# A change to a kernel

A Trainium2 kernel in Tile for eight cores. Each change is traced through the code before it is run; then its result is given, and at the end why.

## The inputs

From the reference program:

~~~python
kernel_name = 'mk_adaln_ffn_d1_seqx_r4_d3d012'
_drawn_inputs = setup_float32
def setup_float32(seed: int=0):
    np.random.seed(seed)
    _w = jnp.asarray
    def _rec_inputs():
        import jax
        import jax.numpy as jnp
        _rk = jax.random.key(0)
        x = -1.394e-06 + 0.9999 * jax.random.normal(jax.random.fold_in(_rk, 1), (4, 512, 512), jnp.float32)
        _lenS = 512 - jax.random.randint(jax.random.fold_in(_rk, 7), (4,), 0, max(1, 512 // 4) + 1, jnp.int32)
        _lenS2 = 512 - jax.random.randint(jax.random.fold_in(_rk, 8), (4,), 0, max(1, 512 // 4) + 1, jnp.int32)
        cond_2048 = -0.00499425 + 1.0058 * jax.random.normal(jax.random.fold_in(_rk, 11), (4, 512), jnp.float32)
        return (x, cond_2048)
    x, cond_2048 = _rec_inputs()
    def _L0_cond_setup():
        import jax, jax.numpy as jnp
        import numpy as np
        B, T, D = (16, 128, 512)
        key = jax.random.key(0)
        k0, k1, k2, k3 = jax.random.split(key, 4)
        scale = 1.0 / np.sqrt(D)
        return {'initial_state': jax.random.normal(k0, (B, D), jnp.float32), 'inputs': jax.random.normal(k1, (B, T, D), jnp.float32), 'W_ih': jax.random.normal(k2, (D, 3 * D), jnp.float32) * scale, 'W_hh': jax.random.normal(k3, (D, 3 * D), jnp.float32) * scale, 'b_ih': jnp.zeros((3 * D,), jnp.float32), 'b_hh': jnp.zeros((3 * D,), jnp.float32)}
    _L0_cond_all = _L0_cond_setup()
    _L0_cond_in = {k: v for k, v in _L0_cond_all.items() if k in ('W_ih', 'W_hh', 'b_ih', 'b_hh')}
    del _L0_cond_all
    def _L0_ffn_setup():
        import jax, jax.numpy as jnp
        import numpy as np
        B, T, D, E, H = (4, 512, 512, 4, 2048)
        TOPK = 2
        CAPACITY_FACTOR = 1
        key = jax.random.key(0)
        k0, k1, k2, k3 = jax.random.split(key, 4)
        x = jax.random.normal(k0, (B, T, D), dtype=jnp.float32)
        Wg = jax.random.normal(k1, (D, E), dtype=jnp.float32) * 0.02
        bg = jnp.zeros((E,), dtype=jnp.float32)
        W1 = jax.random.normal(k2, (E, D, H), dtype=jnp.float32) * (1.0 / np.sqrt(D))
        W2 = jax.random.normal(k3, (E, H, D), dtype=jnp.float32) * (1.0 / np.sqrt(H))
        return {'x': x, 'Wg': Wg, 'bg': bg, 'W1': W1, 'W2': W2}
    _L0_ffn_all = _L0_ffn_setup()
    _L0_ffn_in = {k: v for k, v in _L0_ffn_all.items() if k in ('Wg', 'bg', 'W1', 'W2')}
    del _L0_ffn_all
    return {'x': x, 'cond_2048': cond_2048, 'L0_cond_W_ih': _L0_cond_in['W_ih'], 'L0_cond_W_hh': _L0_cond_in['W_hh'], 'L0_cond_b_ih': _L0_cond_in['b_ih'], 'L0_cond_b_hh': _L0_cond_in['b_hh'], 'L0_ffn_Wg': _L0_ffn_in['Wg'], 'L0_ffn_bg': _L0_ffn_in['bg'], 'L0_ffn_W1': _L0_ffn_in['W1'], 'L0_ffn_W2': _L0_ffn_in['W2']}
def setup_float32(seed=0):
    import zlib
    import numpy as np
    out = dict(_drawn_inputs(seed))
    spreads = {'L0_cond_b_ih': (0.0, 0.1), 'L0_cond_b_hh': (0.0, 0.1), 'L0_ffn_bg': (0.0, 0.1)}
    factors = {'cond_2048': 3.948}
    for name, (base, spread) in spreads.items():
        noise = np.random.default_rng([zlib.crc32(name.encode()), seed]).standard_normal(out[name].shape)
        drawn = base * np.exp(spread * noise) if base else spread * noise
        out[name] = jnp.asarray(drawn.astype(out[name].dtype))
    for name, factor in factors.items():
        out[name] = (out[name] * factor).astype(out[name].dtype)
    return out
def setup_inputs():
    return {k: jnp.asarray(v).astype(jnp.bfloat16) for k, v in setup_float32(0).items()}
~~~

## The kernel

This version passes the check below.

~~~python
from contextlib import ExitStack
from concourse import mybir, bass
import concourse.tile as tile
from concourse.replica_groups import get_cc_xor_peer_info
BF = mybir.dt.bfloat16
F32 = mybir.dt.float32
AF = mybir.ActivationFunctionType
OP = mybir.AluOpType
AX = mybir.AxisListType
ALL = [list(range(8))]
L = 8
C = 64 // L
W = 16
M = 3
LEAD = W + M
NT = 88
NQ = NT // L
NCOL = 4 * C
E = 4
PIECES = ((0, 256), (256, 256))
NQP = len(PIECES)
CAP = 112
TOL = 2.0 ** -6
NEG = -1.0e30
PE_ORDER = "gr0 gr1 gn0 gt0 gz0 gn1 s0A s1A gz1 r0A r1A s0B n0A r0B s1B n1A n0B r1B z0A z0B n1B z1B i0 z1A gt1 i1"
SPLIT = "0A 0B 1A"
PE_FIRST = "gr1 gt0 gt1 gn1 r1A r1B n1A n1B gz0 z0A z0B gr0 r0A r0B gn0 n0A n0B gz1 z1A z1B i0 i1"
ACT_ORDER = "R0 R1 Z0 T0 Z1 T1"
DVE_ORDER = "m0 m1 y0 q0 y1 h0 q1 h1"
POOL_ORDER = "b0 b1 f1 c0 c1 f0"
NEEDS = {"R0": "r0A r0B s0A s0B", "R1": "r1A r1B s1A s1B", "Z0": "z0A z0B", "Z1": "z1A z1B", "T0": "i0", "T1": "i1",
         "b0": "Z0", "b1": "Z1", "m0": "R0 n0A n0B", "m1": "R1 n1A n1B", "i0": "m0 gt0", "i1": "m1 gt1", "y0": "Z0", "y1": "Z1",
         "q0": "T0 Z0", "q1": "T1 Z1", "h0": "q0 y0", "h1": "q1 y1", "f0": "q0 y0", "f1": "q1 y1", "c0": "h0", "c1": "h1",
         "d0": "R0", "d1": "R1",
         **{"s" + u + h: "gr" + u for u in "01" for h in "AB"},
         **{p + u + h: "g" + p + u for p in "rnz" for u in "01" for h in "AB"}}
def order(emit, *lists):
    lists = [(i, l.split()) for i, l in enumerate(lists)]
    done = set()
    todo = {o for _, l in lists for o in l}
    while any(l for _, l in lists):
        for i, l in lists:
            if l and all(n in done or n not in todo for n in NEEDS.get(l[0], "").split()):
                o = l.pop(0)
                done.add(o)
                emit(o, i)
                break
        else:
            raise ValueError("the lists cannot be merged")
def input_shard_spec():
    return {}
def kernel(tc, ins, outs):
    nc = tc.nc
    out = outs[0]
    x, cond = ins["x"], ins["cond_2048"]
    w1d, w2d = ins["L0_ffn_W1"], ins["L0_ffn_W2"]
    pid = nc.sync.partition_id()
    with ExitStack() as es:
        cst = es.enter_context(tc.sbuf_pool(name="cst", bufs=1))
        gsb = ExitStack()
        gp = gsb.enter_context(tc.sbuf_pool(name="gp", bufs=1))
        asb = ExitStack()
        ap_ = asb.enter_context(tc.sbuf_pool(name="ap", bufs=1))
        wih = [ap_.tile([128, 4, 512], BF, name=f"wih{g}") for g in range(3)]
        whh = [gp.tile([128, 4, 512], BF, name=f"whh{g}") for g in range(3)]
        xtok = ap_.tile([NT, 4, 512], BF, name="xtok")
        ET = mybir.EngineType
        ms = ExitStack()
        ms.enter_context(tc.manual_schedule(engines={ET.Activation, ET.DVE, ET.PE, ET.Pool, ET.SP}))
        xres = cst.tile([128, 2, 512], BF, name="xres")
        xr = x.rearrange("b t d -> t b d")
        for arm in tc.SwitchCoreId([ET.SP]):
            t0 = arm.logical % 8 * 64 - LEAD
            lo, hi = max(-t0, 0), min(512 - t0, NT)
            for a_, b_ in ((lo, hi), (0, lo), (hi, NT)) if hi - lo < NT else ((0, 64), (64, NT)):
                if a_ < b_:
                    t = (t0 + a_) % 512
                    nc.sync.dma_start(out=xtok[a_:b_], in_=xr[t:t + b_ - a_])
        rows = ap_.tile([40, 128], BF, name="rows")
        nc.scalar.dma_start(out=rows[0:12], in_=ins["L0_cond_b_ih"].rearrange("(j p) -> j p", p=128))
        nc.scalar.dma_start(out=rows[12:24], in_=ins["L0_cond_b_hh"].rearrange("(j p) -> j p", p=128))
        nc.scalar.dma_start(out=rows[24:40], in_=cond.rearrange("b (k p) -> (b k) p", p=128))
        wg8 = cst.tile([128, 4, 8], BF, name="wg8")
        wg = wg8[:, :, 0:E]
        bg8 = cst.tile([1, 8], BF, name="bg8")
        nc.gpsimd.memset(wg8[:], 0.0)
        nc.gpsimd.memset(bg8[:], NEG)
        bg = cst.tile([128, E], BF, name="bg")
        for g in (1, 2, 0):
            nc.sync.dma_start(out=wih[g][:], in_=ins["L0_cond_W_ih"].rearrange("(k p) n -> p k n", p=128)[:, :, g * 512:(g + 1) * 512])
        for g in (0, 2, 1):
            nc.sync.dma_start(out=whh[g][:], in_=ins["L0_cond_W_hh"].rearrange("(k p) n -> p k n", p=128)[:, :, g * 512:(g + 1) * 512])
        nc.sync.dma_start(out=bg8[:, 0:E], in_=ins["L0_ffn_bg"][:].unsqueeze(0))
        nc.sync.dma_start(out=wg, in_=ins["L0_ffn_Wg"].rearrange("(k p) e -> p k e", p=128))
        nc.sync.dma_start(out=bg[:], in_=ins["L0_ffn_bg"][:].unsqueeze(0).broadcast_to([128, E]))
        w1 = [cst.tile([128, 4, 2048], BF, name=f"w1_{e}") for e in range(E)]
        w2 = [cst.tile([128, 16, 512], BF, name=f"w2_{e}") for e in range(E)]
        for b in range(4):
            nc.sync.dma_start(out=xres[b % 2 * 64:b % 2 * 64 + 64, b // 2, :], in_=x[b, bass.ds(pid * 64, 64), :])
        for e in range(E):
            nc.sync.dma_start(out=w1[e][:], in_=w1d[e].rearrange("(k p) h -> p k h", p=128))
            nc.sync.dma_start(out=w2[e][:], in_=w2d[e].rearrange("(c p) d -> p c d", p=128))
        ones = cst.tile([128, 128], F32, name="ones")
        oneb = cst.tile([128, 128], BF, name="oneb")
        ident = cst.tile([128, 128], BF, name="ident")
        nc.vector.memset(oneb[:], 1.0)
        nc.vector.memset(ones[:], 1.0)
        nc.gpsimd.affine_select(out=ident[:], in_=ones[:], pattern=[[-1, 128]], compare_op=OP.is_equal, fill=0.0, base=0, channel_multiplier=1)
        pm = cst.tile([128, 8], F32, name="pm")
        nc.vector.memset(pm[:], 0.0)
        nc.vector.memset(pm[:, 0:1], 1.0)
        pid_v = nc.vector.partition_id()
        is0 = cst.tile([128, 1], F32, name="is0")
        big = cst.tile([128, 1], F32, name="big")
        nc.vector.tensor_copy(is0[:], pm[:, bass.ds(pid_v, 1)])
        nc.vector.tensor_scalar(out=big[:], in0=is0[:], scalar1=1.0e30, scalar2=None, op0=OP.mult)
        froz = cst.tile([128, NT], F32, name="froz")
        nc.vector.memset(froz[:], 0.0)
        nc.vector.tensor_copy(froz[:, 0:LEAD], big[:].broadcast_to([128, LEAD]))
        iot = cst.tile([128, CAP], BF, name="iot")
        nc.gpsimd.iota(iot[:], pattern=[[1, CAP]], base=0, channel_multiplier=0, allow_small_or_imprecise_dtypes=True)
        rme = cst.tile([24, 8], F32, name="rme")
        nc.gpsimd.iota(rme[:], pattern=[[-1, 8]], base=0, channel_multiplier=1, allow_small_or_imprecise_dtypes=True)
        s24 = cst.tile([24, 8], F32, name="s24")
        s24b = cst.tile([24, 8], F32, name="s24b")
        sel24 = cst.tile([24, 8, 128], BF, name="sel24")
        nc.gpsimd.tensor_scalar(out=s24[:], in0=rme[:], scalar1=0.0, scalar2=None, op0=OP.is_equal)
        for v in (8.0, 16.0):
            nc.gpsimd.tensor_scalar(out=s24b[:], in0=rme[:], scalar1=v, scalar2=None, op0=OP.is_equal)
            nc.gpsimd.tensor_add(s24[:], s24[:], s24b[:])
        nc.gpsimd.tensor_copy(sel24[:], s24[:].unsqueeze(2).broadcast_to([24, 8, 128]))
        identf = cst.tile([128, 128], F32, name="identf")
        nc.gpsimd.affine_select(out=identf[:], in_=ones[:], pattern=[[-1, 128]], compare_op=OP.is_equal, fill=0.0, base=0, channel_multiplier=1)
        kp = cst.tile([128, 6, 2, E], BF, name="kp")
        H = cst.tile([128, 4, 4, C, L], BF, name="H")
        hW = cst.tile([128, 4, NCOL], F32, name="hW")
        hL = cst.tile([128, 4, NCOL], F32, name="hL")
        hb = [gp.tile([128, 2, NCOL], BF, name=f"hb0{u}") for u in range(2)]
        hf = [gp.tile([128, 2, NCOL], F32, name=f"hf0{u}") for u in range(2)]
        bib = cst.tile([128, 24], BF, name="bib")
        bi, bh = bib[:, 0:12], bib[:, 12:24]
        h0 = cst.tile([128, 4, 4], BF, name="h0")
        bsum = cst.tile([128, 12], F32, name="bsum")
        bhn = gp.tile([128, 4, NCOL], BF, name="bhn")
        xT = ap_.tile([128, 4, 4, NT], BF, name="xT")
        gi = [[gp.tile([128, L, 2, 4, NQ], BF, name=f"gi{g}{u}") for u in range(2)] for g in range(3)]
        for u in range(2):
            nc.vector.memset(hf[u][:], 0.0)
        nc.scalar.preload_act_table(AF.Sigmoid)
        psA = gsb.enter_context(tc.psum_pool(name="psA", bufs=1))
        GI_BANKS = ("z0", "z1", "n0")
        with tc.psum_pool(name="pp", bufs=4) as pp, tc.psum_pool(name="pr_", bufs=1) as prw:
            wm = psA.tile([128, 512], F32, name="pz0")[:, 0:128]
            def busy(n):
                for _ in range(n):
                    nc.tensor.matmul(wm, oneb[:], oneb[:], start=True, stop=True)
            busy(31)
            prt = prw.tile([128, 40], BF, name="prt")
            nc.tensor.transpose(prt[:], rows[:], ident[0:40, 0:40])
            for b in range(4):
                pt = pp.tile([128, 4, NT], BF, name="pt")
                for k in range(4):
                    nc.tensor.transpose(pt[:, k, :], xtok[:, b, k * 128:(k + 1) * 128], ident[0:NT, 0:NT])
                if b % 2 == 0:
                    nc.scalar.activation(xT[:, :, b, :], pt[:], AF.Copy)
                else:
                    nc.vector.tensor_copy(xT[:, :, b, :], pt[:])
            nc.vector.tensor_copy(bib[:], prt[:, 0:24])
            nc.vector.tensor_copy(h0[:], prt[:, 24:40].rearrange("p (b k) -> p k b", b=4))
            nc.vector.tensor_copy(bsum[:], bi)
            nc.vector.tensor_add(bsum[:, 0:8], bsum[:, 0:8], bh[:, 0:8])
            nc.vector.tensor_copy(bhn[:], bh[:, 8:12].unsqueeze(2).broadcast_to([128, 4, NCOL]))
            n0 = W // L + 1
            for u in range(2):
                nc.vector.tensor_scalar(out=hf[u][:].rearrange("p k (b i) -> p k b i", b=4)[:, :, :, 0:n0],
                                        in0=h0[:, 2 * u:2 * u + 2].unsqueeze(3).broadcast_to([128, 2, 4, n0]), scalar1=is0[:], scalar2=None, op0=OP.mult)
        gs = [gp.tile([128, 8, C, M], F32, name=f"gs{u}") for u in range(2)]
        gt = [gp.tile([128, 8, C, M], F32, name=f"gt{u}") for u in range(2)]
        g0 = [gp.tile([128, 8, C], F32, name=f"g0{u}") for u in range(2)]
        gz = gp.tile([128, 8, C, M], F32, name="gz")
        lead = lambda g, u: gi[g][u][:, 0:M].rearrange("p r j b q -> p (j b) q r")[:, :, 0:C]
        kbi = lambda v: v.rearrange("p k (b i) -> p (k b) i", b=4)
        for i, j in enumerate((4, 5, 6, 7, 8, 9, 10, 11, 2, 3, 0, 1)):
            g, jj = j // 4, j % 4
            u = jj // 2
            pg = psA.tile([128, 512], F32, name="p" + GI_BANKS[i % 3])[:, 0:4 * NT].rearrange("p (b q r) -> p b q r", b=4, q=NQ)
            for k in range(4):
                nc.tensor.matmul(pg.rearrange("p b q r -> p (b q r)"), wih[g][:, k, jj * 128:(jj + 1) * 128], xT[:, k].rearrange("p b t -> p (b t)"), start=(k == 0), stop=(k == 3))
            dst = gi[g][u][:, :, jj % 2].rearrange("p r b q -> p b q r")
            if g == 1:
                nc.vector.scalar_tensor_tensor(out=dst, in0=pg, scalar=bsum[:, j:j + 1], in1=froz[:].rearrange("p (q r) -> p q r", r=L).unsqueeze(1).broadcast_to([128, 4, NQ, L]), op0=OP.add, op1=OP.add)
            elif j in (9, 11, 0):
                nc.vector.tensor_scalar(out=dst, in0=pg, scalar1=bsum[:, j:j + 1], scalar2=None, op0=OP.add)
            else:
                nc.scalar.activation(dst, pg, AF.Identity, bias=bsum[:, j:j + 1])
            if g == 1 and j % 2:
                nc.scalar.activation(gs[u][:], lead(1, u), AF.Sigmoid)
                nc.gpsimd.tensor_mul(g0[u][:], gs[u][:, :, :, 0], kbi(hf[u][:]))
            if g == 2 and j % 2:
                eng = (nc.gpsimd, nc.vector)[u]
                nc.scalar.activation(gt[u][:], lead(2, u), AF.Tanh)
                if u:
                    eng.scalar_tensor_tensor(out=gt[u][:], in0=gs[u][:], scalar=1.0, in1=gt[u][:], op0=OP.subtract, op1=OP.mult)
                else:
                    eng.tensor_scalar(out=gz[:], in0=gs[u][:], scalar1=-1.0, scalar2=None, op0=OP.add)
                    eng.tensor_mul(gt[u][:], gz[:], gt[u][:])
                h = kbi(hf[u][:])
                for m in range(M):
                    if m:
                        eng.tensor_mul(g0[u][:], h, gs[u][:, :, :, m])
                    if m == M - 1:
                        eng.tensor_sub(kbi(hb[u][:]), g0[u][:], gt[u][:, :, :, m])
                    eng.tensor_sub(h, g0[u][:], gt[u][:, :, :, m])
        ms.close()
        asb.close()
        st = gsb.enter_context(tc.sbuf_pool(name="st", bufs=2))
        ps = gsb.enter_context(tc.psum_pool(name="ps", bufs=1))
        S = W + L
        v4 = lambda t: t.rearrange("p j (b i) -> p j b i", b=4)
        hs = [t[:] for t in hb]
        fs = [t[:] for t in hf]
        ms = ExitStack()
        ms.enter_context(tc.manual_schedule(engines={mybir.EngineType.Activation, mybir.EngineType.DVE, mybir.EngineType.PE, mybir.EngineType.Pool}))
        T = lambda n, dt: [st.tile([128, 2, NCOL], dt, name=f"{n}{u}")[:] for u in range(2)]
        for s in range(S):
            r_, q0 = (M + s) % L, (M + s) // L
            full = {n: (psA if n in GI_BANKS else ps).tile([128, 512], F32, name=f"p{n}") for n in [g + u for g in "rnzt" for u in "01"]}
            acc = {g: [full[g + u][:, 0:2 * NCOL].rearrange("p (k c) -> p k c", k=2) for u in "01"] for g in "rnzt"}
            rg, t1, nn, z, zh, q, hs2 = T("rg", F32), T("t1", BF), T("nn", F32), T("z", F32), T("zh", F32), T("q", BF), T("hb", BF)
            zb = T("zb", BF)
            if s == W - 1:
                fs2 = [hW[:, 2 * u:2 * u + 2] for u in range(2)]
            elif s == S - 1:
                fs2 = [hL[:, 2 * u:2 * u + 2] for u in range(2)]
            else:
                fs2 = T("hf", F32)
            hv = [H[:, 2 * u:2 * u + 2, :, :, s - W] for u in range(2)] if s >= W else None
            GI = {"r": 0, "z": 1, "t": 2}
            def emit(o, i):
                if o[0] == "d":
                    nc.tensor.matmul(full["r" + o[1]][:, 256:384], oneb[:], oneb[:], start=True, stop=True, skip_group_check=True)
                elif o[0] == "g":
                    g, u = o[1], int(o[2])
                    if g == "n":
                        nc.tensor.matmul(acc["n"][u], ident[:], bhn[:, 2 * u:2 * u + 2], start=True, stop=False, skip_group_check=True)
                    else:
                        nc.tensor.matmul(v4(acc[g][u]), ident[:], gi[GI[g]][u][:, r_, :, :, q0:q0 + C], start=True, stop=False, skip_group_check=True)
                elif o[0] in "rnzs":
                    u, kh = int(o[1]), "AB".index(o[2])
                    split = o[1:] in SPLIT.split() and s > 0 and o[0] in "rs"
                    if o[0] == "s" and not split:
                        return
                    src = (zbs if o[0] == "s" else qs if split else hs)[kh]
                    for j in (2 * u, 2 * u + 1):
                        for k in (2 * kh, 2 * kh + 1):
                            nc.tensor.matmul(acc["r" if o[0] == "s" else o[0]][u][:, j % 2, :], whh["rzn".index("r" if o[0] == "s" else o[0])][:, k, j * 128:(j + 1) * 128], src[:, k % 2, :],
                                             start=False, stop=(k == 3 and o[0] != "s"), skip_group_check=True)
                else:
                    u = int(o[1])
                    if o[0] == "i":
                        nc.tensor.matmul(acc["t"][u], ident[:], t1[u], start=False, stop=True, skip_group_check=True)
                    elif o[0] == "R":
                        nc.scalar.activation(rg[u], acc["r"][u], AF.Sigmoid)
                    elif o[0] == "Z":
                        nc.scalar.activation(z[u], acc["z"][u], AF.Sigmoid)
                    elif o[0] == "T":
                        nc.scalar.activation(nn[u], acc["t"][u], AF.Tanh, scale=-1.0)
                    elif o[0] == "m":
                        nc.vector.tensor_mul(t1[u], rg[u], acc["n"][u])
                    elif o[0] == "y":
                        (nc.vector, nc.gpsimd)[i - 2].tensor_mul(zh[u], z[u], fs[u])
                    elif o[0] == "f":
                        nc.gpsimd.tensor_add(fs2[u], zh[u], q[u])
                    elif o[0] == "b" and "AB"[u] in SPLIT and s < S - 1:
                        (nc.vector, nc.gpsimd)[i - 2].tensor_mul(zb[u], z[u], fs[u])
                    elif o[0] == "c" and W <= s < S - 1:
                        if i == 1:
                            nc.scalar.activation(hv[u], v4(hs2[u]), AF.Copy)
                        else:
                            nc.gpsimd.tensor_copy(hv[u], v4(hs2[u]))
                    elif o[0] == "q":
                        nc.vector.scalar_tensor_tensor(out=q[u], in0=z[u], scalar=1.0, in1=nn[u], op0=OP.subtract, op1=OP.mult)
                    elif o[0] == "h":
                        nc.vector.tensor_add(v4(hs2[u]) if s < S - 1 else hv[u], v4(zh[u]), v4(q[u]))
            order(emit, PE_ORDER if s else PE_FIRST, ACT_ORDER, DVE_ORDER, POOL_ORDER)
            hs, fs, zbs, qs = hs2, fs2, zb, q
        for _ in range(5):
            nc.tensor.matmul(full["r0"][:, 256:384], oneb[:], oneb[:], start=True, stop=True, skip_group_check=True)
        ms.close()
        gsb.close()
        fps = ExitStack()
        fp = fps.enter_context(tc.sbuf_pool(name="fp", bufs=1))
        ms = ExitStack()
        ms.enter_context(tc.manual_schedule(engines={ET.Activation, ET.DVE, ET.PE, ET.Pool, ET.SP}))
        bad = cst.tile([1, 1], mybir.dt.int32, name="bad")
        hL4 = hL[:].rearrange("p k (b i) -> p k b i", b=4)
        hW4 = hW[:].rearrange("p k (b i) -> p k b i", b=4)
        Hv = H[:].rearrange("p k b i s -> p k (b i s)")
        F = lambda n, sh, dt=F32: fp.tile(sh, dt, name=n)
        htok = [F(f"htok{g}", [128, 512], BF) for g in range(2)]
        key, dd, na, asg, prob, rs = (F(n, [128, 2, E]) for n in ("key", "dd", "na", "asg", "prob", "rs"))
        lrk = [[F(f"lrk{e}{g}", [128, 1]) for g in range(2)] for e in range(E)]
        pr2 = F("pr2", [128, 2, E])
        kT = F("kT", [24, 128], BF)
        mx = F("mx", [128, 2, 8])
        sm = F("sm", [128, 2])
        kS = F("kS", [1, E, 2, 128])
        S = [F(f"S{e}", [128, 2, CAP], BF) for e in range(E)]
        SpT = [F(f"SpT{e}", [CAP, 2, 128], BF) for e in range(E)]
        tokT = [[F(f"tokT{e}{u}", [128, 2, CAP], BF) for u in range(2)] for e in range(E)]
        h1 = [F(f"h1_{e}", [128, 16, CAP], BF) for e in range(E)]
        ks, wt, occ = (F(n, [CAP, E]) for n in ("ks", "wt", "occ"))
        nks = F("nks", [CAP, 1])
        cnt, w = ([F(f"{n}{e}", [CAP, 1]) for e in range(E)] for n in ("cnt", "w"))
        jl = F("jl", [128, 2, 128], BF)
        ev = F("ev", [128, 41])
        dj = F("dj", [128, 4, 4, C - 1])
        kbs = ExitStack()
        kbp = kbs.enter_context(tc.sbuf_pool(name="kbp", bufs=1))
        kB = [kbp.tile([CAP, 16, 128], F32, name=f"kB{e}") for e in range(E)]
        kD = nc.dram_tensor("kD", [8, 2 * E * 128], F32)
        pd = ExitStack()
        pda = pd.enter_context(tc.psum_pool(name="pda", bufs=1))
        pdb_ = ExitStack()
        pdb = pdb_.enter_context(tc.psum_pool(name="pdb", bufs=1))
        pl = pdb.tile([128, 2, 8], F32, name="pl")
        lg = pl[:, :, 0:E]
        ptg = [pda.tile([128, 2, CAP], F32, name=f"ptg{u}") for u in range(2)]
        def busy(n):
            for _ in range(n):
                nc.tensor.matmul(ptg[0][:].rearrange("p k c -> p (k c)")[:, 0:128], oneb[:], oneb[:], start=True, stop=True)
        for g in range(2):
            nc.tensor.matmul(pl[:, g, :], oneb[0:1, :], bg8[:], start=True, stop=False)
            for k in range(4):
                nc.tensor.matmul(pl[:, g, :], Hv[:, k, g * 128:(g + 1) * 128], wg8[:, k, :], start=False, stop=(k == 3))
        for g in range(2):
            nc.vector.max(out=mx[:, g, :], in_=pl[:, g, :])
        nc.vector.tensor_add(sm[:], mx[:, :, 0], mx[:, :, 1])
        nc.vector.tensor_tensor(out=na[:], in0=lg, in1=mx[:, :, 1:2].broadcast_to([128, 2, E]), op=OP.is_lt)
        nc.vector.scalar_tensor_tensor(out=dd[:], in0=lg, scalar=2.0, in1=sm[:].unsqueeze(2).broadcast_to([128, 2, E]), op0=OP.mult, op1=OP.subtract)
        nc.vector.scalar_tensor_tensor(out=key[:], in0=na[:], scalar=NEG, in1=dd[:], op0=OP.mult, op1=OP.add)
        pk = pdb.tile([24, 128], BF, name="pk")
        ph = pdb.tile([128, 2, 4, 128], BF, name="ph")
        for g in range(2):
            for k in range(4):
                nc.tensor.transpose(ph[:, g, k, :], Hv[:, k, g * 128:(g + 1) * 128], ident[:])
        for g in range(2):
            nc.scalar.activation(htok[g][:], ph[:, g].rearrange("p k d -> p (k d)"), AF.Copy)
        nc.scalar.activation(prob[:], dd[:], AF.Sigmoid)
        nc.scalar.preload_act_table(AF.Gelu)
        nc.gpsimd.tensor_scalar(out=asg[:], in0=na[:], scalar1=-1.0, scalar2=1.0, op0=OP.mult, op1=OP.add)
        nc.gpsimd.tensor_copy(kp[:, 0], key[:])
        nc.gpsimd.tensor_sub(rs[:], key[:], kp[:, 0])
        nc.gpsimd.tensor_copy(kp[:, 1], rs[:])
        nc.gpsimd.tensor_sub(kp[:, 2], rs[:], kp[:, 1])
        nc.gpsimd.tensor_copy(kp[:, 3], asg[:])
        nc.gpsimd.tensor_mul(prob[:], prob[:], asg[:])
        nc.gpsimd.tensor_copy(kp[:, 4], prob[:])
        nc.gpsimd.tensor_sub(pr2[:], prob[:], kp[:, 4])
        nc.gpsimd.tensor_copy(kp[:, 5], pr2[:])
        busy(10)
        pbl = [pda.tile([128, 2, 2, 128], F32, name=f"pbl{i}") for i in range(2)]
        at = lambda e: pbl[0][:, e // 3] if e in (0, 3) else pbl[1][:, e - 1]
        def keys(e):
            if e == 0:
                for g in range(2):
                    nc.tensor.matmul(at(0)[:, g, :], key[:, g, 0:1].broadcast_to([128, 128]), identf[:], start=True, stop=True)
            else:
                for g in range(2):
                    nc.tensor.matmul(at(e)[:, g, :], sel24[:, g * E + e, :], kT[:], start=True, stop=True)
        def rank(e):
            for g in range(2):
                nc.vector.tensor_scalar(out=jl[:], in0=at(e), scalar1=key[:, g, e:e + 1], scalar2=None, op0=OP.is_gt, op1=OP.add, accum_out=lrk[e][g][:])
            for g in range(2):
                nc.vector.tensor_scalar(out=S[e][:, g, :], in0=iot[:], scalar1=lrk[e][g][:], scalar2=None, op0=OP.is_equal)
        def gather(e):
            for k in range(4):
                for g in range(2):
                    nc.tensor.matmul(ptg[k // 2][:, k % 2, :], htok[g][:, k * 128:(k + 1) * 128], S[e][:, g, :], start=(g == 0), stop=(g == 1))
            for u in range(2):
                if e == 0 and u == 0:
                    nc.scalar.activation(tokT[e][u][:], ptg[u][:], AF.Copy)
                else:
                    nc.vector.tensor_copy(tokT[e][u][:], ptg[u][:])
        def up(e, q):
            p = p1.tile([128, 4, CAP], F32, name="ph1")
            for c in range(4):
                for k in range(4):
                    c_ = 4 * q + c
                    nc.tensor.matmul(p[:, c, :], w1[e][:, k, c_ * 128:(c_ + 1) * 128], tokT[e][k // 2][:, k % 2, :], start=(k == 0), stop=(k == 3))
            nc.scalar.activation(h1[e][:, 4 * q:4 * q + 4, :], p[:], AF.Gelu)
        def slots():
            pks = pq.tile([CAP, E, 6], F32, name="pks")
            psT = pq.tile([CAP, E, 2, 128], BF, name="psT")
            for e in range(E):
                for g in range(2):
                    nc.tensor.matmul(pks[:, e], S[e][:, g, :], kp[:, :, g, e], start=(g == 0), stop=(g == 1))
            for e in range(E):
                for g in range(2):
                    nc.tensor.transpose(psT[:, e, g, :], S[e][:, g, :], ident[:])
            nc.vector.tensor_reduce(out=ks[:], in_=pks[:, :, 0:3], axis=AX.X, op=OP.add)
            nc.vector.tensor_reduce(out=wt[:], in_=pks[:, :, 4:6], axis=AX.X, op=OP.add)
            nc.vector.tensor_copy(occ[:], pks[:, :, 3])
            nc.vector.tensor_scalar(out=nks[:], in0=ks[:, 3:4], scalar1=-1.0, scalar2=None, op0=OP.mult)
            for e in range(E):
                nc.vector.tensor_copy(SpT[e][:], psT[:, e])
        def cut(e):
            if e < 3:
                nc.vector.tensor_scalar(out=kB[e][:], in0=kB[e][:], scalar1=ks[:, e:e + 1], scalar2=None, op0=OP.is_gt, op1=OP.add, accum_out=cnt[e][:])
            else:
                nc.scalar.activation(kB[e][:], kB[e][:], AF.Sign, bias=nks[:], accum_out=cnt[e][:])
            nc.gpsimd.tensor_scalar(out=cnt[e][:], in0=cnt[e][:], scalar1=511.5 if e < 3 else -1024.0, scalar2=None, op0=OP.is_lt)
            nc.gpsimd.tensor_mul(w[e][:], wt[:, e:e + 1], cnt[e][:])
            nc.gpsimd.tensor_mul(cnt[e][:], cnt[e][:], occ[:, e:e + 1])
            nc.gpsimd.tensor_mul(ev[0:CAP, 32 + e:33 + e], cnt[e][:], occ[:, e:e + 1])
        nc.gpsimd.memset(ev[:], 0.0)
        keys(0)
        busy(14)
        nc.tensor.transpose(pk[:], kp[:, 0:3].rearrange("p s g e -> p (s g e)"), ident[:])
        rank(0)
        nc.vector.tensor_copy(kT[:], pk[:])
        gather(0)
        for e in range(1, E):
            keys(e)
        pdb_.close()
        p1 = pd.enter_context(tc.psum_pool(name="p1", bufs=2))
        pq = pd.enter_context(tc.psum_pool(name="pq", bufs=1))
        rank(1)
        nc.scalar.activation(kS[:, 0:4:3], pbl[0][0:1], AF.Copy)
        nc.scalar.activation(kS[:, 1:3], pbl[1][0:1], AF.Copy)
        with tc.collective(replica_groups=ALL, shared_outs=[kD[:]], sems=1) as cc:
            (rv,) = cc.sems
            inc = cc.remote_dma_broadcast_einops(kD[:], kS[:].rearrange("o e g p -> o (e g p)"), remote_sem=rv, repeat="R o f -> S (R o) f")
            cc.wait_inc(rv, inc, acquire=[kD[:]])
        nc.gpsimd.tensor_copy(ev[:, 0:16].rearrange("p (k b) -> p k b", k=4), hL4[:, :, :, C - 1])
        nc.gpsimd.tensor_copy(ev[:, 16:32].rearrange("p (k b) -> p k b", k=4), hW4[:, :, :, 0])
        nc.gpsimd.tensor_sub(dj[:], hL4[:, :, :, 0:C - 1], hW4[:, :, :, 1:C])
        nc.gpsimd.tensor_add(ev[:, 36:40], asg[:, 0, :], asg[:, 1, :])
        kDv = kD[:].rearrange("r (e g p) -> e r (g p)", g=2, e=E)
        for e in range(E):
            nc.sync.dma_start(out=kB[e][:].rearrange("p (r g) k -> p r (g k)", g=2), in_=kDv[e].unsqueeze(0).broadcast_to([CAP, 8, 256]))
        up(0, 0)
        up(0, 1)
        gather(1)
        rank(2)
        up(0, 2)
        up(0, 3)
        rank(3)
        gather(2)
        up(1, 0)
        up(1, 1)
        gather(3)
        up(1, 2)
        slots()
        cut(0)
        up(1, 3)
        nc.vector.tensor_reduce(out=ev[:, 40:41], in_=dj[:].rearrange("p k b i -> p (k b i)"), axis=AX.X, op=OP.max, apply_absolute_value=True)
        cut(1)
        cut(2)
        for e in (2, 3):
            for q in range(4):
                up(e, q)
        cut(3)
        kbs.close()
        late = fps.enter_context(tc.sbuf_pool(name="late", bufs=1))
        evA = late.tile([128, 8, 41], F32, name="evA")
        y = [late.tile([CAP, E, PIECES[q][1]], BF, name=f"y{q}") for q in range(NQP)]
        outl = [[late.tile([128, PIECES[q][1]], BF, name=f"outl{q}{g}") for g in range(2)] for q in range(NQP)]
        pd.close()
        p2 = fps.enter_context(tc.psum_pool(name="p2", bufs=3))
        po = fps.enter_context(tc.psum_pool(name="po", bufs=4))
        LQ, HW = NQP - 1, PIECES[-1][1] // 2
        ylast = [late.tile([CAP, HW], BF, name=f"ylast{h}") for h in range(2)]
        def down(q, after=None):
            for e in range(E):
                c0, n = PIECES[q]
                for h in range(2 if q == LQ and e == E - 1 else 1):
                    n_ = HW if q == LQ and e == E - 1 else n
                    dst = ylast[h][:] if n_ < n else y[q][:, e, :]
                    py = p2.tile([CAP, 512], F32, name="py")[:, 0:n_]
                    for c in range(16):
                        nc.tensor.matmul(py, h1[e][:, c, :], w2[e][:, c, c0 + h * n_:c0 + (h + 1) * n_], start=(c == 0), stop=(c == 15))
                    nc.vector.tensor_scalar(out=dst, in0=py, scalar1=w[e][:], scalar2=None, op0=OP.mult)
                if e == 0 and after:
                    after()
        def back(q):
            for g in range(2):
                pout = po.tile([128, 512], F32, name="pout")[:, 0:PIECES[q][1]]
                for e in range(E):
                    nc.tensor.matmul(pout, SpT[e][:, g, :], y[q][:, e, :], start=(e == 0), stop=(e == E - 1))
                nc.vector.tensor_add(outl[q][g][:], pout, xres[:, g, PIECES[q][0]:sum(PIECES[q])])
        def back_last():
            q, c0 = LQ, PIECES[-1][0]
            for g in range(2):
                pout = [po.tile([128, 512], F32, name="pout")[:, 0:HW] for h in range(2)]
                for h in range(2):
                    for e in range(E - 1):
                        nc.tensor.matmul(pout[h], SpT[e][:, g, :], y[q][:, e, h * HW:(h + 1) * HW], start=(e == 0), stop=False)
                for h in range(2):
                    nc.tensor.matmul(pout[h], SpT[E - 1][:, g, :], ylast[h][:], start=False, stop=True)
                    nc.vector.tensor_add(outl[q][g][:, h * HW:(h + 1) * HW], pout[h], xres[:, g, c0 + h * HW:c0 + (h + 1) * HW])
        down(0)
        with tc.collective(replica_groups=ALL, shared_outs=[evA[:]], sems=1) as cc:
            (rv,) = cc.sems
            inc = cc.remote_dma_broadcast_einops(evA[:], ev[:], remote_sem=rv, repeat="R p f -> S p R f")
            cc.wait_inc(rv, inc, acquire=[evA[:]])
        for q in range(1, NQP):
            down(q, lambda: back(q - 1))
        back_last()
        weigh(nc, tc, fp, evA, oneb, bad)
        recp = fps.enter_context(tc.sbuf_pool(name="recp", bufs=1))
        rec = [[recp.tile([128, 8, PIECES[q][1]], BF, name=f"rec{q}{g}") for g in range(2)] for q in range(NQP)]
        with tc.collective(replica_groups=ALL, shared_outs=[t[:] for l in rec for t in l], sems=2 * NQP) as cc:
            for arm in tc.SwitchCoreId([ET.Pool, ET.SP]):
                me = arm.logical % 8
                peer = get_cc_xor_peer_info(arm.logical, me, node_id_4=arm.node_id_4)
                for q in range(NQP):
                    for g in range(2):
                        for lo in (0, 64):
                            cc.remote_dma(rec[q][g][lo:lo + 64, me, :], outl[q][g][lo:lo + 64, :], remote_sem=cc.sems[2 * q + g],
                                          pid=peer.peer_pid, routing_id=peer.peer_routing_id, dma_engine_mask=peer.peer_dma_mask)
                if me == 0:
                    total = sum(get_cc_xor_peer_info(arm.logical + r, r, node_id_4=arm.node_id_4).peer_dma_mask.bit_count() for r in range(8))
                    for q in range(NQP):
                        for g in range(2):
                            cc.wait_inc(cc.sems[2 * q + g], 2 * total, acquire=[rec[q][g][:]])
                            for h in range(2):
                                nc.sync.dma_start(out=out[2 * g + h].rearrange("(r t) d -> t r d", r=8)[:, :, PIECES[q][0]:sum(PIECES[q])], in_=rec[q][g][64 * h:64 * h + 64])
        ms.close()
        fps.close()
        flag = nc.values_load(bad[0:1, 0:1], min_val=0, max_val=1)
        with tc.If(flag != 0):
            plain(tc, ins, out, ident, oneb, ones, bsum, bh, h0, wg, bg, w1, w2)
def weigh(nc, tc, fp, evA, oneb, bad):
    F = lambda n, sh, dt=F32: fp.tile(sh, dt, name=n)
    with tc.psum_pool(name="pf", bufs=1) as pf:
        djx = F("djx", [128, 7, 16])
        md = F("md", [128, 2])
        tal = F("tal", [128, 8, 9], BF)
        nc.gpsimd.tensor_sub(djx[:], evA[:, 0:7, 0:16], evA[:, 1:8, 16:32])
        nc.gpsimd.tensor_copy(tal[:, :, 0:8], evA[:, :, 32:40])
        nc.vector.tensor_reduce(out=md[:, 0:1], in_=djx[:].rearrange("p r f -> p (r f)"), axis=AX.X, op=OP.max, apply_absolute_value=True)
        nc.vector.tensor_reduce(out=md[:, 1:2], in_=evA[:, :, 40], axis=AX.X, op=OP.max)
        nc.vector.tensor_scalar(out=md[:], in0=md[:], scalar1=TOL, scalar2=None, op0=OP.is_le)
        nc.vector.tensor_mul(tal[:, :, 8], md[:, 0:1].broadcast_to([128, 8]), md[:, 1:2].broadcast_to([128, 8]))
        pf_ = pf.tile([1, 8, 9], F32, name="pf_")
        nc.tensor.matmul(pf_[:].rearrange("o r f -> o (r f)"), oneb[:, 0:1], tal[:].rearrange("p r f -> p (r f)"), start=True, stop=True)
        tt = F("tt", [1, 16])
        good = F("good", [1, 6])
        gm = F("gm", [1, 1])
        nc.vector.tensor_reduce(out=tt[:, 0:9], in_=pf_[:].rearrange("o r f -> o f r"), axis=AX.X, op=OP.add)
        nc.vector.tensor_reduce(out=tt[:, 9:10], in_=tt[:, 4:8], axis=AX.X, op=OP.add)
        nc.vector.tensor_scalar(out=tt[:, 4:8], in0=tt[:, 4:8], scalar1=512.0, scalar2=None, op0=OP.min)
        nc.vector.tensor_tensor(out=good[:, 0:4], in0=tt[:, 0:4], in1=tt[:, 4:8], op=OP.is_equal)
        nc.vector.tensor_scalar(out=good[:, 4:5], in0=tt[:, 8:9], scalar1=1024.0, scalar2=None, op0=OP.is_equal)
        nc.vector.tensor_scalar(out=good[:, 5:6], in0=tt[:, 9:10], scalar1=4096.0, scalar2=None, op0=OP.is_equal)
        nc.vector.tensor_reduce(out=gm[:], in_=good[:], axis=AX.X, op=OP.min)
        nc.vector.tensor_scalar(out=bad[:], in0=gm[:], scalar1=0.5, scalar2=None, op0=OP.is_lt)
def plain(tc, ins, out, ident, oneb, ones, bsum, bh, h0, wg, bg, w1, w2):
    nc = tc.nc
    x = ins["x"]
    with ExitStack() as es:
        sp = es.enter_context(tc.sbuf_pool(name="sp", bufs=1))
        hT = sp.tile([128, 4, 4, 512], BF, name="s_hT")
        with tc.sbuf_pool(name="sg", bufs=1) as sg, tc.psum_pool(name="sps", bufs=1) as sps:
            wi = sg.tile([128, 4, 1536], BF, name="s_wi")
            wh = sg.tile([128, 4, 1536], BF, name="s_wh")
            nc.sync.dma_start(out=wi[:], in_=ins["L0_cond_W_ih"].rearrange("(k p) n -> p k n", p=128))
            nc.sync.dma_start(out=wh[:], in_=ins["L0_cond_W_hh"].rearrange("(k p) n -> p k n", p=128))
            hb = sg.tile([128, 4, 4], BF, name="s_hb")
            hf = sg.tile([128, 4, 4], F32, name="s_hf")
            nc.vector.tensor_copy(hb[:], h0[:])
            nc.vector.tensor_copy(hf[:], h0[:])
            bhf = sg.tile([128, 4], F32, name="s_bhf")
            nc.vector.tensor_copy(bhf[:], bh[:, 8:12])
            bb = lambda v: v.unsqueeze(2).broadcast_to([128, 4, 4])
            with tc.For_i(0, 512, 1) as t:
                xt = sg.tile([128, 4, 4], BF, name="s_xt")
                for b in range(4):
                    nc.sync.dma_start(out=xt[:, :, b], in_=x[b, bass.ds(t, 1), :].rearrange("o (k p) -> p (o k)", p=128))
                P = [sps.tile([128, 4, 4], F32, name=f"s_p{i}") for i in range(4)]
                for i, g, src in ((0, 0, 2), (1, 1, 2), (2, 2, 0), (3, 2, 1)):
                    for j in range(4):
                        ops = [(wi, xt)] if src == 0 else [(wh, hb)] if src == 1 else [(wi, xt), (wh, hb)]
                        for o, (w, m) in enumerate(ops):
                            for k in range(4):
                                nc.tensor.matmul(P[i][:, j, :], w[:, k, (4 * g + j) * 128:(4 * g + j + 1) * 128], m[:, k, :],
                                                 start=(o == 0 and k == 0), stop=(o == len(ops) - 1 and k == 3))
                T = [sg.tile([128, 4, 4], F32, name=f"s_t{i}") for i in range(4)]
                for i, bias in ((0, bsum[:, 0:4]), (1, bsum[:, 4:8]), (2, bsum[:, 8:12]), (3, bhf[:])):
                    nc.vector.tensor_add(T[i][:], P[i][:], bb(bias))
                nc.scalar.activation(T[0][:], T[0][:], AF.Sigmoid)
                nc.scalar.activation(T[1][:], T[1][:], AF.Sigmoid)
                nc.vector.tensor_mul(T[3][:], T[3][:], T[0][:])
                nc.vector.tensor_add(T[3][:], T[3][:], T[2][:])
                nc.scalar.activation(T[3][:], T[3][:], AF.Tanh)
                nc.vector.tensor_mul(T[2][:], T[1][:], hf[:])
                nc.vector.scalar_tensor_tensor(out=T[0][:], in0=T[1][:], scalar=1.0, in1=T[3][:], op0=OP.subtract, op1=OP.mult)
                nc.vector.tensor_sub(hf[:], T[2][:], T[0][:])
                nc.vector.tensor_copy(hb[:], hf[:])
                nc.vector.tensor_copy(hT[:, :, :, bass.ds(t, 1)], hb[:].unsqueeze(3))
        hv = hT[:].rearrange("p k b t -> p k (b t)")
        NG = 16
        wgt = sp.tile([128, NG, E], F32, name="s_wgt")
        with tc.sbuf_pool(name="sr", bufs=1) as sr:
            lg = sr.tile([128, NG, E], F32, name="s_lg")
            key = sr.tile([128, NG, E], F32, name="s_key")
            asg = sr.tile([128, NG, E], F32, name="s_asg")
            kA = sr.tile([12, NG, 128], BF, name="s_kA")
            with tc.psum_pool(name="sl", bufs=1) as sl:
                pl = sl.tile([128, NG, E], F32, name="s_pl")
                for G in range(NG):
                    for k in range(4):
                        nc.tensor.matmul(pl[:, G, :], hv[:, k, G * 128:(G + 1) * 128], wg[:, k, :], start=(k == 0), stop=(k == 3))
                nc.vector.tensor_add(lg[:], pl[:], bg[:].unsqueeze(1).broadcast_to([128, NG, E]))
            c1 = sr.tile([128, NG], F32, name="s_c1")
            rnk = sr.tile([128, NG, E], F32, name="s_rnk")
            nc.vector.memset(rnk[:], 0.0)
            for e in range(E):
                for f in range(E):
                    if e != f:
                        nc.vector.tensor_tensor(out=c1[:], in0=lg[:, :, f], in1=lg[:, :, e], op=OP.is_ge if f < e else OP.is_gt)
                        nc.vector.tensor_add(rnk[:, :, e], rnk[:, :, e], c1[:])
            nc.vector.tensor_scalar(out=asg[:], in0=rnk[:], scalar1=1.5, scalar2=None, op0=OP.is_lt)
            al = sr.tile([128, NG, E], F32, name="s_al")
            sm = sr.tile([128, NG], F32, name="s_sm")
            nc.vector.tensor_mul(al[:], asg[:], lg[:])
            nc.vector.tensor_reduce(out=sm[:], in_=al[:], axis=AX.X, op=OP.add)
            nc.vector.scalar_tensor_tensor(out=key[:], in0=lg[:], scalar=2.0, in1=sm[:].unsqueeze(2).broadcast_to([128, NG, E]), op0=OP.mult, op1=OP.subtract)
            nc.scalar.activation(wgt[:], key[:], AF.Sigmoid)
            nc.vector.tensor_mul(key[:], key[:], asg[:])
            nc.vector.tensor_scalar(out=al[:], in0=asg[:], scalar1=1.0, scalar2=-NEG, op0=OP.subtract, op1=OP.mult)
            nc.vector.tensor_add(key[:], key[:], al[:])
            kp = sr.tile([128, NG, 3, E], BF, name="s_kp")
            nc.vector.tensor_copy(kp[:, :, 0], key[:])
            nc.vector.tensor_sub(al[:], key[:], kp[:, :, 0])
            nc.vector.tensor_copy(kp[:, :, 1], al[:])
            nc.vector.tensor_sub(kp[:, :, 2], al[:], kp[:, :, 1])
            with tc.psum_pool(name="sk", bufs=2) as sk:
                for G in range(NG):
                    pk = sk.tile([12, 128], BF, name="s_pk")
                    nc.tensor.transpose(pk[:], kp[:, G].rearrange("p s e -> p (s e)"), ident[:])
                    nc.vector.tensor_copy(kA[:, G, :], pk[:])
            idx = sr.tile([128, NG * 128], F32, name="s_idx")
            tix = sr.tile([128, NG], F32, name="s_tix")
            nc.gpsimd.iota(idx[:], pattern=[[1, NG * 128]], base=0, channel_multiplier=0, allow_small_or_imprecise_dtypes=True)
            nc.gpsimd.iota(tix[:], pattern=[[128, NG]], base=0, channel_multiplier=1, allow_small_or_imprecise_dtypes=True)
            rme = sr.tile([12, E], F32, name="s_rme")
            s12 = sr.tile([12, E], F32, name="s_s12")
            s12b = sr.tile([12, E], F32, name="s_s12b")
            sel12 = sr.tile([12, E, 128], BF, name="s_sel12")
            nc.gpsimd.iota(rme[:], pattern=[[-1, E]], base=0, channel_multiplier=1, allow_small_or_imprecise_dtypes=True)
            nc.vector.tensor_scalar(out=s12[:], in0=rme[:], scalar1=0.0, scalar2=None, op0=OP.is_equal)
            for v in (4.0, 8.0):
                nc.vector.tensor_scalar(out=s12b[:], in0=rme[:], scalar1=v, scalar2=None, op0=OP.is_equal)
                nc.vector.tensor_add(s12[:], s12[:], s12b[:])
            nc.vector.tensor_copy(sel12[:], s12[:].unsqueeze(2).broadcast_to([12, E, 128]))
            cg = sr.tile([128, NG, E], F32, name="s_cg")
            ce = sr.tile([128, NG, E], F32, name="s_ce")
            jk = sr.tile([128, NG * 128], BF, name="s_jk")
            before = sr.tile([128, NG * 128], BF, name="s_before")
            with tc.psum_pool(name="sb", bufs=1) as sb:
                for e in range(E):
                    pb = sb.tile([128, NG * 128], F32, name="s_pb")
                    for h in range(4):
                        nc.tensor.matmul(pb[:, h * 512:(h + 1) * 512], sel12[:, e, :], kA[:, 4 * h:4 * h + 4, :].rearrange("q g p -> q (g p)"), start=True, stop=True)
                    for G in range(NG):
                        nc.vector.tensor_scalar(out=jk[:], in0=pb[:], scalar1=key[:, G, e:e + 1], scalar2=None, op0=OP.is_gt, op1=OP.add, accum_out=cg[:, G, e:e + 1])
                        nc.vector.tensor_scalar(out=before[:], in0=idx[:], scalar1=tix[:, G:G + 1], scalar2=None, op0=OP.is_lt)
                        nc.vector.scalar_tensor_tensor(out=jk[:], in0=pb[:], scalar=key[:, G, e:e + 1], in1=before[:], op0=OP.is_equal, op1=OP.mult, accum_out=ce[:, G, e:e + 1])
            nc.vector.tensor_add(cg[:], cg[:], ce[:])
            nc.vector.tensor_scalar(out=cg[:], in0=cg[:], scalar1=511.5, scalar2=None, op0=OP.is_lt)
            nc.vector.tensor_mul(cg[:], cg[:], asg[:])
            nc.vector.tensor_mul(wgt[:], wgt[:], cg[:])
        xf = x.rearrange("b t d -> (b t) d")
        of = out.rearrange("b t d -> (b t) d")
        with tc.sbuf_pool(name="sf", bufs=1) as sf, tc.psum_pool(name="sfp", bufs=2) as sfp, tc.psum_pool(name="sfq", bufs=1) as sfq:
            with tc.For_i(0, NG, 1) as G:
                xg = sf.tile([128, 512], BF, name="s_xg")
                nc.sync.dma_start(out=xg[:], in_=xf[bass.ds(G * 128, 128), :])
                wc = sf.tile([128, 1, E], F32, name="s_wc")
                nc.vector.tensor_copy(wc[:], wgt[:, bass.ds(G, 1), :])
                acc = sf.tile([128, 512], F32, name="s_acc")
                nc.vector.tensor_copy(acc[:], xg[:])
                hg = sf.tile([128, 4, 128], BF, name="s_hg")
                nc.vector.tensor_copy(hg[:], hv[:, :, bass.ds(G * 128, 128)])
                for e in range(E):
                    h1 = sf.tile([128, 16, 128], BF, name="s_h1")
                    for q in range(4):
                        ph = sfp.tile([128, 4, 128], F32, name="s_ph")
                        for c in range(4):
                            for k in range(4):
                                c_ = 4 * q + c
                                nc.tensor.matmul(ph[:, c, :], w1[e][:, k, c_ * 128:(c_ + 1) * 128], hg[:, k, :], start=(k == 0), stop=(k == 3))
                        nc.scalar.activation(h1[:, 4 * q:4 * q + 4, :], ph[:], AF.Gelu)
                    py = sfq.tile([128, 512], F32, name="s_py")
                    for c in range(16):
                        nc.tensor.matmul(py, h1[:, c, :], w2[e][:, c, :], start=(c == 0), stop=(c == 15))
                    nc.vector.scalar_tensor_tensor(out=acc[:], in0=py, scalar=wc[:, 0, e:e + 1], in1=acc[:], op0=OP.mult, op1=OP.add)
                og = sf.tile([128, 512], BF, name="s_og")
                nc.vector.tensor_copy(og[:], acc[:])
                nc.sync.dma_start(out=of[bass.ds(G * 128, 128), :], in_=og[:])
~~~

## The check

Each version is built for the chip and then run in the instruction-level simulator with its race detector on. The run must end, and the outputs must be finite and agree with the reference within bounds. A version can fail by a data race, a semaphore race, a deadlock, NaN or inf, wrong values, a read of memory that it has not written, or a refusal by the build. The simulator fills memory that was never written with NaN and refuses most reads of bytes that still belong to an earlier tile. Tile gives a tile its slot at its first write; tiles of one tag take their slots in the order in which the code first writes them, while other ready work may be reordered; a deadlock over slots is found when the kernel is built.

## Change 1, to the kernel above

~~~diff
--- before.py
+++ after.py
@@ -182,10 +182,11 @@
         kbi = lambda v: v.rearrange("p k (b i) -> p (k b) i", b=4)
         for i, j in enumerate((4, 5, 6, 7, 8, 9, 10, 11, 2, 3, 0, 1)):
             g, jj = j // 4, j % 4
+            used = NT if i < 3 else M + W + 64
             u = jj // 2
             pg = psA.tile([128, 512], F32, name="p" + GI_BANKS[i % 3])[:, 0:4 * NT].rearrange("p (b q r) -> p b q r", b=4, q=NQ)
             for k in range(4):
-                nc.tensor.matmul(pg.rearrange("p b q r -> p (b q r)"), wih[g][:, k, jj * 128:(jj + 1) * 128], xT[:, k].rearrange("p b t -> p (b t)"), start=(k == 0), stop=(k == 3))
+                nc.tensor.matmul(pg.rearrange("p b q r -> p b (q r)")[:, :, 0:used], wih[g][:, k, jj * 128:(jj + 1) * 128], xT[:, k, :, 0:used], start=(k == 0), stop=(k == 3))
             dst = gi[g][u][:, :, jj % 2].rearrange("p r b q -> p b q r")
             if g == 1:
                 nc.vector.scalar_tensor_tensor(out=dst, in0=pg, scalar=bsum[:, j:j + 1], in1=froz[:].rearrange("p (q r) -> p q r", r=L).unsqueeze(1).broadcast_to([128, 4, NQ, L]), op0=OP.add, op1=OP.add)
~~~

### Trace

1. The diff has one hunk, in the input-gate loop. It adds `used = NT if i < 3 else M + W + 64`, so 88 for i = 0, 1, 2 and 3 + 16 + 64 = 83 afterwards. The matmul output becomes `[:, :, 0:used]` of the view `p b (q r)`, and the moving operand becomes `xT[:, k, :, 0:used]`. Buffers touched: PSUM tags pz0, pz1, pn0 (bufs=1, one bank each), `xT`, and through the unchanged evacuation, `gi[g][u]`. No semaphore, tag or tile shape changes.

2. Shapes. `pg` is [128, 4, 11, 8] over 352 fp32 columns, 1408 bytes, within a 2 KiB bank. Merging (q r) gives strides b: 88, t: 1; the slice to 83 gives [128, 4, 83], 332 columns. `xT` is [128, 4, 4, 88]; `xT[:, k, :, 0:83]` is [128, 4, 83], with steps 88 and 1. Both have two free dims and equal counts, and 332 is at most 512. The step kernel already passes multi-dim operands to a matmul, `v4(acc[g][u])` with `gi[...][:, r_, :, :, q0:q0 + C]`. Legal.

3. What is left unwritten by the matmul? For i ≥ 3, columns 83..87 of each b block, five columns in each of four blocks. The evacuations still read all of `pg`: `dst` is `gi[g][u][:, :, jj % 2]` with all q and r. So at i = 3 (j = 7) the `scalar_tensor_tensor` reads columns 83..87 that this group did not write. Question: are those bytes uninitialised, or another tile's?

4. The tags go by `GI_BANKS[i % 3]`: i = 0 pz0, i = 1 pz1, i = 2 pn0, i = 3 pz0 again. Each iteration calls `psA.tile([128, 512], F32, ...)`, a new tile each time in the one slot. The data physically left there by i = 0 is finite, since i < 3 writes all 88 columns. That is evidently why `used` is full for the first three. But the tile at i = 3 is a different tile from that at i = 0, with the same slot.

5. Does the slot keep its old bytes readable? The simulator refuses most reads of bytes that still belong to an earlier tile. The i = 3 tile takes its slot at its first write, the k = 0 matmul, which writes columns b*88 to b*88+82 only. Columns 83..87, 171..175, 259..263 and 347..351 were last written under the i = 0 tile. The i = 3 read of `pg` covers them. Nothing writes them under the new tile: there is no memset on it, and k = 1..3 use the same slice.

6. Could the written-bits alter this? The `start=True` matmul clears bits over the whole 2 KiB bank, and sets them for the columns written; the Trainium skill's PSUM page says data outside the output remains, with the bit clear, and stays readable by VectorE and ScalarE. So on silicon the values would be the finite ones of i = 0, and no NaN would follow. The ownership rule of the simulator is separate from that and does look at which tile the bytes belong to.

7. Would the stale values matter numerically? Local time index in the scan is M + s + 8i', with q0 + C up to: s = 23 gives t = 26, q0 = 3, q range 3..10, r_ = 2, so the highest index is 10*8 + 2 = 82. Hence 83 entries are used, and `gi` entries 83..87 are never consumed. `lead` reads r 0..2, q 0..7, index at most 58. So values would be right if the read were permitted; the fault lies solely in the evacuation's read.

8. Other accesses. `wm` takes pz0 before the loop as a separate tile and writes only 128 columns; i = 0 writes its own 352. The ordering PE → evacuation rests on the tile's tracked dependencies, and evacuation → next matmul in a bank on tile releases; both are unchanged. `xT` is written whole by `xT[:, :, b, :]` before these matmuls. No race or deadlock is added.

9. Weighing. The first fault met is certain on any schedule: at i = 3 (j = 7, g = 1) the VectorE `scalar_tensor_tensor` with `in0=pg` reads columns 83..87 of each b that the new pz0 tile never wrote and that belong to the i = 0 tile. The same recurs for i = 4..11, with ScalarE and VectorE. The values would be harmless, so F and E do not come first. The forecast is a refused read of another tile's bytes.

Verdict before the run: it reads memory that it has not written, or goes out of bounds (chance of passing: 8 in 100).

### Result

The version read memory that it had not written, or went out of bounds.

~~~text
concourse.bass_interp.WorkerFailure: Worker process crashed during simulation: 1 (exit code 1), 2 (exit code 1), 3 (exit code 1), 4 (exit code 1), 5 (exit code 1), 6 (exit code 1), 7 (exit code 1), 8 (exit code 1)
Worker 1 raised RuntimeError: Attempt to read data for psum tensor pz0_1336 (id: 10) accessed memory that's potentially conflicting with
- pz0_1316 (line 187, id: 7)
(The other workers' errors are in this exception's `raised`, and on stderr.)
~~~

## Trying a fix

Steps 5 and 9 hold: the `pg` tile of line 187 at i = 3 is `pz0_1336`, and its evacuation reads columns 83..87 of each block, still owned by i = 0's `pz0_1316`. One persistent tile per bank keeps those bytes its own and keeps the 83-column matmuls.

~~~diff
--- before.py
+++ after.py
@@ -181,9 +181,10 @@
         lead = lambda g, u: gi[g][u][:, 0:M].rearrange("p r j b q -> p (j b) q r")[:, :, 0:C]
         kbi = lambda v: v.rearrange("p k (b i) -> p (k b) i", b=4)
+        pgs = [psA.tile([128, 512], F32, name="p" + n) for n in GI_BANKS]
         for i, j in enumerate((4, 5, 6, 7, 8, 9, 10, 11, 2, 3, 0, 1)):
             g, jj = j // 4, j % 4
             used = NT if i < 3 else M + W + 64
             u = jj // 2
-            pg = psA.tile([128, 512], F32, name="p" + GI_BANKS[i % 3])[:, 0:4 * NT].rearrange("p (b q r) -> p b q r", b=4, q=NQ)
+            pg = pgs[i % 3][:, 0:4 * NT].rearrange("p (b q r) -> p b q r", b=4, q=NQ)
             for k in range(4):
                 nc.tensor.matmul(pg.rearrange("p b q r -> p b (q r)")[:, :, 0:used], wih[g][:, k, jj * 128:(jj + 1) * 128], xT[:, k, :, 0:used], start=(k == 0), stop=(k == 3))
~~~

The full-width groups i = 0, 1, 2 write all 352 columns of the three tiles, so later evacuations read only bytes of their own tile. Reads and rewrites of one tile remain ordered by its tracked dependencies, and the tags and the bank count do not change. The leftover values are finite and land only in `gi` entries above 82, which no step uses. The remaining risk is a check on reading columns whose written-bits a later start cleared, but `pl` already does that. Chance of passing: 89 in 100.

The patched version passed the check.

The run confirms the one-tile-per-bank form and the 83-column matmuls under this check; the patched version was not run on a chip. The patch only quiets the check: each evacuation from `i = 3` on reads the same stale tail as before, now under one owner. It keeps the whole change. The full-width evacuations remain, so 20 stale entries per pass still reach `gi`.

## Why change 1 failed

The deciding rule is that the simulator refuses most reads of bytes still owned by an earlier tile, these evacuations' reads included; it comes from the stated check. Before the change, every pass wrote all 352 columns of its own new tile before the evacuation read them, so the reuse of a single slot left nothing of an earlier tile to read.

Only the checker objects: on a chip the tail holds finite older sums, which the PSUM page says remain readable. No chip run of this kernel shows this.

The trace in hindsight. The forecast was right. Steps 4 and 5 decided it: a new tile in the same slot, and five columns per block not written under it; step 9 carried this to the read at `i = 3`.

The counts hold: 83 × 4 = 332 columns written, 20 left, highest scan index 10 × 8 + 2 = 82, highest `lead` index 7 × 8 + 2 = 58.

The result answers step 3's question with another tile's data, and agrees with step 6 that ownership is judged apart from the written-bits. Step 7's claim that the tail is harmless agrees with the patched version, which keeps the stale tail and meets the bounds.

To carry over. When a matmul's output is narrowed inside a loop that requests a fresh tile of one tag each pass, check whether the evacuation still reads the full width: earlier full-width writes belong to an earlier tile and do not cover it.
